# A change to a kernel

A Trainium2 kernel in Tile. Each change is traced through the code before it is run; then its result is given, and at the end why.

## The kernel

This version passes the check below. Parts that the changes do not touch are left out, as marked.

~~~python
from contextlib import ExitStack
import concourse.bass as bass
import concourse.tile as tile
from concourse import mybir
from concourse.masks import make_identity, make_upper_triangular
from concourse._compat import with_exitstack
F32 = mybir.dt.float32
I32 = mybir.dt.int32
U32 = mybir.dt.uint32
AF = mybir.ActivationFunctionType
ALU = mybir.AluOpType
AX = mybir.AxisListType
PSUM = bass.MemoryType.PSUM
P = 128
B, S, H = 4, 1024, 256
S2 = 154
HK = S2 // 2
NT = S // P
NC2 = H // P
NH, HD = 16, 16
EXB = 10
QW = 256
NG = NH // 4
MH, MD = 4, 64
MR = 31
VW = HD + 1
VP = NH * VW + 16
NE, D = 8, 512
NF = D // P
WE = 3 * NC2 * D
RW = H + 2
TILES = 72
CAUSAL_W = 0.7
META_W = (0.9 - 0.8) / 0.2 * 0.3
LN_EPS = 1e-5
def run(gen):
    for _ in gen:
        pass
@with_exitstack
def decoder_layer(ctx: ExitStack, tc: tile.TileContext, a, out):
    nc = tc.nc
    ctx.enter_context(nc.allow_non_contiguous_dma(reason="bias columns"))
    const = ctx.enter_context(tc.tile_pool(name="const", bufs=1))
    ypool = ctx.enter_context(tc.tile_pool(name="y", bufs=1))
    pbig = ctx.enter_context(tc.tile_pool(name="pbig", bufs=2, space=PSUM))
    pone = ctx.enter_context(tc.tile_pool(name="pone", bufs=3, space=PSUM))
    pacc = ctx.enter_context(tc.tile_pool(name="pacc", bufs=1, space=PSUM))
    def big():
        return pbig.tile([P, 2, 512], F32, tag="big", name="big")
    def small():
        return pone.tile([P, 512], F32, tag="one", name="one")
    def acc():
        return pacc.tile([P, 512], F32, tag="acc", name="acc")
    def flat(t):
        return t.rearrange("p a b -> p (a b)")
    xd = a["x"].rearrange("b (t p) d -> b p t d", p=P)
    od = out.rearrange("b (t p) d -> b p t d", p=P)
    ys = []
    def load_y(b):
        ys.append(ypool.tile([P, NT, H], F32, tag="y", name=f"y{b}", bufs=2))
        nc.sync.dma_start(ys[b], xd[b])
    load_y(0)
    ident = const.tile([P, P], F32, name="ident")
    make_identity(nc, ident)
    eps_t = const.tile([P, 1], F32, name="eps_t")
    nc.vector.memset(eps_t, LN_EPS)
    tiny_t = const.tile([P, 1], F32, name="tiny_t")
    nc.vector.memset(tiny_t, 1e-9)
    zero_t = const.tile([P, 1], F32, name="zero_t")
    nc.gpsimd.memset(zero_t, 0.0)
    prob = const.tile([P, B * NT, NE], F32, name="prob")
    gw = const.tile([P, NC2, NE], F32, name="gw")
    dram = ctx.enter_context(tc.tile_pool(name="dram", bufs=1, space=bass.MemoryType.DRAM))
    scratch = dram.tile([TILES * P, RW], F32, name="scratch")
    kept = [dram.tile([S, H], F32, name=f"kept{b}") for b in range(B - 2)]
    result = dram.tile([2 * B * S + TILES * P, H], F32, name="result")
    def iota(dst, pattern, base, per_partition):
        nc.gpsimd.iota(
            dst,
            pattern=pattern,
            base=base,
            channel_multiplier=per_partition,
            allow_small_or_imprecise_dtypes=True,
        )
    def ln_stats(y, t, mv, work):
        st = work.tile([P, nc.vector.BN_STATS_DIM], F32, tag="bnst", name="bnst", bufs=3)
        nc.vector.bn_stats(st, y[:, t, :])
        nc.vector.bn_aggr(mv[:, t, :], st)
    def ln_rstd(mv, work, lo, hi):
        n = hi - lo
        rstd = work.tile([P, NT], F32, tag="rstd", name="rstd", bufs=2)
        nc.scalar.activation(rstd[:, :n], mv[:, lo:hi, 1], AF.Sqrt, bias=eps_t)
        nc.vector.reciprocal(rstd[:, :n], rstd[:, :n])
        return rstd
    def ln_apply(y, t, mv, rstd, i):
        nc.vector.tensor_scalar(
            y[:, t, :], y[:, t, :], mv[:, t, 0:1], rstd[:, i : i + 1], ALU.subtract, ALU.mult
        )
    def transpose_tokens(dst, y, only=None):
        for c in range(NC2) if only is None else (only,):
            ps = big()
            for t in range(NT):
                nc.tensor.transpose(
                    ps[:, t // 4, (t % 4) * P : (t % 4 + 1) * P], y[:, t, c * P : (c + 1) * P], ident
                )
            nc.scalar.copy(dst[:, c, :], flat(ps))
    with tc.tile_pool(name="wA", bufs=1) as wA, tc.tile_pool(name="work", bufs=2) as work:
        def load_plain(name, src, n):
            t = wA.tile([P, src.shape[0] // P, n], F32, tag=name, name=name)
            nc.sync.dma_start(t, src.rearrange("(c p) n -> p c n", p=P))
            return t
        def load_head_cols(name, src):
            st = work.tile([P, NC2, H], F32, tag="ex", name="stage", bufs=EXB)
            nc.sync.dma_start(st, src.rearrange("(c p) n -> p c n", p=P))
            t = wA.tile([P, NC2, NH, 32], F32, tag=name, name=name)
            nc.gpsimd.memset(t, 0.0)
            for c in range(NC2):
                nc.gpsimd.tensor_copy(
                    t[:, c, :, 0:HD], st[:, c, :].rearrange("p (h d) -> p h d", d=HD)
                )
            return t.rearrange("p c h w -> p c (h w)")
        def load_head_bias(name, src):
            t = wA.tile([P, NG], F32, tag=name, name=name)
            nc.vector.memset(t, 0.0)
            v = src.rearrange("(g j d) -> j d g", j=4, d=HD)
            for j in range(4):
                nc.sync.dma_start(t[32 * j : 32 * j + HD, :], v[j])
            return t
        def load_cols(name, src):
            t = wA.tile([P, src.shape[0] // P], F32, tag=name, name=name)
            nc.sync.dma_start(t, src.rearrange("(c p) -> p c", p=P))
            return t
        def load_bcast(name, src):
            t = wA.tile([P, H], F32, tag=name, name=name)
            nc.sync.dma_start(t, src.unsqueeze(0).to_broadcast([P, H]))
            return t
        pads = work.tile([P, 2, S], F32, tag="ctok", name="pads", bufs=1)
        nc.vector.memset(pads[:, 0, :], 0.0)
        idv = ident.rearrange("p (j w) -> p j w", w=HD)
        last_of = const.tile([P, 1], F32, name="last_of")
        nc.vector.reduce_sum(last_of, idv[:, :, HD - 1], axis=AX.X)
        nc.vector.tensor_scalar(pads[:, 1, :], pads[:, 0, :], last_of, None, ALU.subtract)
        qkd = [dram.tile([NG * P, S], F32, name=n) for n in ("q_rows", "k_rows")]
        def rows_of(i, half, lo):
            return qkd[i].rearrange("(t h w) s -> t h w s", t=NC2, w=32)[half, :, lo : lo + HD, :]
        mxcol = []
        for i in range(2):
            m = wA.tile([P, 2, 4, 32], F32, name=f"mxcol_{i}")
            nc.gpsimd.memset(m, 0.0)
            mxcol.append(m)
        wq = load_plain("wq", a["L0_attn_Wq"], H)
        bq = load_cols("bq", a["L0_attn_bq"])
        cgs = work.tile([P, NC2, NH], F32, tag="cgs", name="cgs", bufs=1)
        nc.sync.dma_start(cgs, a["L0_attn_cg_W"].rearrange("(c p) h -> p c h", p=P))
        cgw = wA.tile([P, NC2, NH, HD], F32, tag="cgw", name="cgw")
        for c in range(NC2):
            nc.gpsimd.tensor_copy(cgw[:, c], cgs[:, c, :].unsqueeze(2).to_broadcast([P, NH, HD]))
        cgw = cgw.rearrange("p c h w -> p c (h w)")
        am = work.tile([18, NH], F32, tag="am", name="am", bufs=1)
        nc.sync.dma_start(am[0:16, :], a["L0_attn_am_W"])
        nc.sync.dma_start(am[16:17, :], a["L0_attn_am_b"].unsqueeze(0))
        nc.sync.dma_start(am[17:18, :], a["L0_attn_cg_b"].unsqueeze(0))
        amr = work.tile([18, NH, HD], F32, tag="ex", name="amr", bufs=EXB)
        nc.vector.tensor_copy(amr, am.unsqueeze(2).to_broadcast([18, NH, HD]))
        amr = amr.rearrange("p h w -> p (h w)")
        cons = work.tile([18, 1], F32, tag="cons", name="cons", bufs=1)
        nc.vector.memset(cons, 1.0)
        nc.sync.dma_start(cons[0:16, :], a["L0_attn_cons_vec"].unsqueeze(1))
        cgb = wA.tile([P, NC2], F32, tag="cgb", name="cgb")
        ps = small()
        for g in range(NC2):
            nc.tensor.matmul(
                ps[:, g : g + 1], amr[:, g * P : (g + 1) * P], cons, start=True, stop=True
            )
        nc.vector.tensor_scalar(cgb, ps[:, 0:NC2], 0.5, None, ALU.mult)
        wk = load_plain("wk", a["L0_attn_Wk"], H)
        bk = load_cols("bk", a["L0_attn_bk"])
        wv = load_plain("wv", a["L0_attn_Wv"], H)
        bv = load_bcast("bv", a["L0_attn_bv"])
        for i in range(2):
            for half in range(NC2):
                nc.sync.dma_start(rows_of(i, half, HD), pads[:, i, :])
        def load_mha(k, w_out):
            win = load_plain(k + "win", a[f"L0_attn_{k}_Win"], 3 * H)
            bin_ = a[f"L0_attn_{k}_bin"]
            mbq = load_cols(k + "bq", bin_[0:H])
            mbk = load_cols(k + "bk", bin_[H : 2 * H])
            mbv = load_bcast(k + "bv", bin_[2 * H : 3 * H])
            wout = load_plain(k + "wout", a[f"L0_attn_{k}_Wout"], H)
            bout = load_cols(k + "bout", a[f"L0_attn_{k}_bout"])
            nc.vector.tensor_scalar(bout, bout, w_out, None, ALU.mult)
            return win, mbq, mbk, mbv, wout, bout
        ca = load_mha("ca", CAUSAL_W)
        bo = load_bcast("bo", a["L0_attn_bo"])
        def ex_tile(shape, name):
            return work.tile(shape, F32, tag="ex", name=name, bufs=EXB)
        def biased(out, ps, bias, low):
            nc.vector.tensor_tensor_reduce(
                out=out,
                in0=ps,
                in1=bias,
                scale=-1.0,
                scalar=3.0e38,
                op0=ALU.add,
                op1=ALU.min,
                accum_out=low,
            )
        def qk_tile(name):
            return work.tile([P, S], F32, tag="qk", name=name, bufs=6)
        def project(w, lo, xT):
            ps = big()
            for tb in range(2):
                for c in range(NC2):
                    nc.tensor.matmul(
                        ps[:, tb, :],
                        w[:, c, lo : lo + P],
                        xT[:, c, tb * 512 : (tb + 1) * 512],
                        start=(c == 0),
                        stop=(c == NC2 - 1),
                    )
            return ps
        def values(xT, w, lo, bias, v, heads, d, pad):
            for t in range(NT):
                ps = small()
                for c in range(NC2):
                    nc.tensor.matmul(
                        ps[:, 0:H],
                        xT[:, c, t * P : (t + 1) * P],
                        w[:, c, lo : lo + H],
                        start=(c == 0),
                        stop=(c == NC2 - 1),
                    )
                n = heads * (d + pad)
                nc.vector.tensor_tensor(
                    v[:, t, 0:n].rearrange("p (h w) -> p h w", w=d + pad)[:, :, 0:d],
                    ps[:, 0:H].rearrange("p (h d) -> p h d", d=d),
                    bias.rearrange("p (h d) -> p h d", d=d),
                    ALU.add,
                )
                yield
        class Clock:
            def __init__(self):
                self.now, self.due = 0, []
            def later(self, n, fn):
                self.due.append((self.now + n, fn))
            def step(self):
                self.now += 1
                ready = [f for at, f in self.due if at <= self.now]
                self.due = [(at, f) for at, f in self.due if at > self.now]
                for f in ready:
                    f()
            def finish(self):
                while self.due:
                    self.step()
        def maxima_rows(mx, q):
            n = mx.shape[1]
            ps = small()
            for t in range(n):
                nc.tensor.transpose(
                    ps[:, t * P : (t + 1) * P], mx[:, t].rearrange("p j w -> p (j w)"), ident
                )
            nc.vector.tensor_tensor(q, ps[:, 0 : n * P], q, ALU.add)
        def divide(avs, g, t0, n, ctok):
            ps = small()
            for t in range(n):
                nc.tensor.transpose(ps[:, t * P : (t + 1) * P], avs[:, t * P : (t + 1) * P], ident)
            pv = ps[:, 0 : n * P].rearrange("p (t j w) -> p t j w", t=n, w=32)
            rs = work.tile([P, 4, 4], F32, tag="rs", name="rs")
# ... lines 269 to 276 left out
            )
        def to_features(ctok, dst, scale):
            for c in range(NC2):
                for half in range(2):
# ... lines 281 to 291 left out
        class Self:
            def __init__(self, xT, v, ctok):
                self.xT, self.v, self.ctok = xT, v, ctok
                self.clock = Clock()
                self.st = [{} for _ in range(NG)]
# ... lines 297 to 316 left out
            def load(self, g):
                for i, n in enumerate("qk"):
                    t = self.st[g][n] = qk_tile(n)
                    nc.sync.dma_start(t, qkd[i][g * P : (g + 1) * P, :])
            def maxima(self, n):
# ... lines 322 to 325 left out
                if s == 0:
                    st["mxp", part] = work.tile([P, 2, 2, 4], F32, tag="mxp", name="mxp")
# ... lines 328 to 340 left out
                if s == 7:
                    mx = mxcol[u % 2]
                    def rows():
                        nc.vector.tensor_tensor(
                            mx[:, :, :, MR], mxp[:, :, 0, :], mxp[:, :, 1, :], ALU.max
                        )
                        maxima_rows(mx, st["q"][:, part * QW : (part + 1) * QW])
                    self.clock.later(2, rows)
            def exponentials(self, n, alone):
# ... lines 350 to 378 left out
                if s in (3, 7):
                    def product():
# ... lines 381 to 392 left out
                        avs = work.tile([P, QW], F32, tag="avq", name="avq", bufs=3)
# ... lines 394 to 417 left out
        def mha_units(qk, v, weight, cx):
# ... lines 419 to 435 left out
            def exponentials(u, pss):
                t = u % NT
                if t % 4 == 0:
                    sums[u // 4] = work.tile([P, 4, 2], F32, tag="sums", name="sums", bufs=3)
                sm = sums[u // 4]
                nmx = work.tile([P, 2], F32, tag="nmx", name="nmx", bufs=3)
# ... lines 442 to 469 left out
            def product(u):
# ... lines 471 to 485 left out
                if t % 4 == 3:
                    avs = work.tile([P, 512], F32, tag="avs", name="avs")
                    nc.scalar.copy(avs, av)
                    sm = sums[u // 4]
                    rs = work.tile([P, 4, 2], F32, tag="rs2", name="rs2")
                    nc.vector.reciprocal(rs, sm)
                    rb = work.tile([P, 4, 2, MD], F32, tag="rb", name="rb", bufs=1)
# ... lines 493 to 516 left out
        def out_features(w, cx, c):
            ps = big()
            for tb in range(2):
                for pair in range(2):
                    nc.tensor.matmul(
                        ps[:, tb, :],
                        w[4][:, pair, c * P : (c + 1) * P],
                        cx[:, pair, tb * 512 : (tb + 1) * 512],
                        start=(pair == 0),
                        stop=(pair == 1),
                    )
            return ps
        class Cross:
            def __init__(self, xT, kx, vx, bias, ctok):
                self.xT, self.kx, self.vx, self.ctok = xT, kx, vx, ctok
                self.bias = bias
                self.clock = Clock()
                self.q, self.ex, self.pt = {}, {}, {}
            def project_q(self, g):
                q = self.q[g] = qk_tile("xq")
                qs = project(xwq, g * P, self.xT)
                nc.vector.tensor_scalar(
                    q, flat(qs), xbq[:, g : g + 1], HD**-0.5, ALU.add, ALU.mult
                )
            def scores(self, n):
# ... lines 542 to 556 left out
                mx = work.tile([P, 4], F32, tag="xmx", name="xmx", bufs=3)
# ... lines 558 to 592 left out
            def product(self, n):
# ... lines 594 to 606 left out
                avs = work.tile([P, QW], F32, tag="avq", name="avx", bufs=3)
                nc.scalar.copy(avs, av[:, 0:QW])
                self.clock.later(2, lambda: divide(avs, g, 2 * tp, 2, self.ctok))
        def close_sublayer(y, product):
            mv = work.tile([P, NT, nc.vector.BN_AGGR_DIM], F32, tag="mv", name="mv")
# ... lines 612 to 621 left out
            for t in range(NT):
                ln_apply(y, t, mv, rstd, t)
                if t % 2 == 1:
                    yield
        def add_bias(y, bias):
            for t in range(NT):
                nc.gpsimd.tensor_tensor(y[:, t, :], y[:, t, :], bias, ALU.add)
        lead = 12
        begun = {}
        def begin(b):
            y = ys[b]
            xT = work.tile([P, NC2, S], F32, tag="xT", name="xT", bufs=1)
# ... lines 634 to 636 left out
            v16 = work.tile([P, NT, VP], F32, tag="v16", name="v16", bufs=1)
# ... lines 638 to 643 left out
            v64 = work.tile([P, NT, H], F32, tag="v64", name="v64", bufs=1)
# ... lines 645 to 652 left out
        def end(b, cx4):
            y = ys[b]
            def cross_out(ps, tok):
                for c in range(NC2):
                    nc.tensor.matmul(
                        ps, cx4[:, c, tok], xwo[:, c, :], start=(c == 0), stop=(c == NC2 - 1)
                    )
            yield from close_sublayer(y, cross_out)
            x2T = work.tile([P, NC2, S], F32, tag="cm", name="x2T", bufs=1)
# ... lines 662 to 694 left out
        nds = wA.tile([P, 1], F32, tag="nds", name="nds")
        nc.sync.dma_start(nds, a["ds"].to_broadcast([P, 1]))
        nds2 = work.tile([P, 1], F32, tag="nds2", name="nds2", bufs=1)
# ... lines 698 to 700 left out
        for b in range(B):
            y = ys[b]
            bias = work.tile([P, NT, S2], F32, tag="bias", name="bias", bufs=1)
            nc.sync.dma_start(bias, a["fside_BxSxS2_0"][b].rearrange("(t p) k -> p t k", p=P))
            cn = work.tile([HK, 2, H], F32, tag="cn", name="cn", bufs=1)
            nc.sync.dma_start(cn, a["ctx_1024"][b].rearrange("(c p) d -> p c d", p=HK))
            sa, xT, v64 = begun[b]
            sa.ctok = ctok = work.tile([P, NT, H], F32, tag="ctok", name="ctok", bufs=1)
            total = 16 * 8
            caq = mha_project(ca, xT)
            qk = None
            units = None
            for n in range(total):
                g, s = divmod(n, 32)
                if n + lead < total:
                    sa.maxima(n + lead)
                sa.exponentials(n, n + lead >= total)
                if g < 3 and s == 4:
                    sa.load(g + 1)
                if g == 3 and s in (4, 9, 14, 19):
                    next(caq)
                if g == 3 and s == 20:
# ... lines 723 to 727 left out
                    cx2 = work.tile([P, NC2, S], F32, tag="cx", name="cx2", bufs=1)
                    units = mha_units(qk, v64, CAUSAL_W, cx2)
                if g == 3 and s in (24, 28):
                    next(units)
                if b == 0 and n == 40:
                    empty = work.tile([P, RW], F32, tag="rb", name="empty", bufs=1)
                    nc.gpsimd.memset(empty, 0.0)
                    nc.sync.dma_start(
                        scratch.rearrange("(t p) w -> p t w", p=P),
                        empty.unsqueeze(1).to_broadcast([P, TILES, RW]),
                    )
                next(behind, None)
                sa.clock.step()
            sa.clock.finish()
            cm = work.tile([P, NC2, S], F32, tag="cm", name="cm", bufs=1)
            fill = to_features(ctok, cm, 1.0 - CAUSAL_W)
            for _ in units:
                next(fill, None)
            for c in range(NC2):
                ps = out_features(ca, cx2, c)
                nc.vector.scalar_tensor_tensor(
                    cm[:, c, :], flat(ps), ca[5][:, c : c + 1], cm[:, c, :], ALU.add, ALU.add
                )
            v64m = work.tile([P, NT, H], F32, tag="v64", name="v64m", bufs=1)
            cx3 = work.tile([P, NC2, S], F32, tag="cx", name="cx3", bufs=1)
# ... lines 753 to 763 left out
            for c in range(NC2):
                nc.gpsimd.tensor_scalar(
                    cm[:, c, :], cm[:, c, :], 1.0 - META_W, mc[5][:, c : c + 1], ALU.mult, ALU.add
                )
            ahead = begin(b + 1) if b + 1 < B else iter(())
            for c in range(NC2):
                ps = out_features(mc, cx3, c)
                nc.vector.tensor_tensor(cm[:, c, :], flat(ps), cm[:, c, :], ALU.add)
                next(ahead, None)
            def self_out(ps, tok):
                for c in range(NC2):
                    nc.tensor.matmul(
                        ps, cm[:, c, tok], wo[:, c, :], start=(c == 0), stop=(c == NC2 - 1)
                    )
            for _ in close_sublayer(y, self_out):
                next(ahead, None)
            cT = work.tile([P, NC2, S2], F32, tag="cT", name="cT", bufs=1)
            ps = big()
            for c in range(NC2):
                for k in range(2):
                    nc.tensor.transpose(
                        ps[:, c, k * HK : (k + 1) * HK],
                        cn[:, k, c * P : (c + 1) * P],
                        ident[0:HK, 0:HK],
                    )
            nc.scalar.copy(cT, ps[:, :, 0:S2])
            kx = work.tile([P, NG, S2], F32, tag="kx", name="kx", bufs=1)
            ps = big()
# ... lines 792 to 800 left out
            for g in range(NG):
                nc.scalar.activation(
                    kx[:, g, :],
                    ps[:, g // 2, (g % 2) * S2 : (g % 2 + 1) * S2],
                    AF.Identity,
                    bias=xbk[:, g : g + 1],
                )
            vx = work.tile([HK, 2, VP], F32, tag="vx", name="vx", bufs=1)
            nc.gpsimd.memset(vx, 1.0)
            for k in range(2):
                ps = small()
                for c in range(NC2):
                    nc.tensor.matmul(
# ... lines 814 to 819 left out
                nc.vector.tensor_tensor(
                    vx[:, k, 0 : NH * VW].rearrange("p (h w) -> p h w", w=VW)[:, :, 0:HD],
                    ps[0:HK, 0:H].rearrange("p (h d) -> p h d", d=HD),
                    xbv[0:HK].rearrange("p (h d) -> p h d", d=HD),
                    ALU.add,
                )
            bf = bias.rearrange("p t k -> p (t k)")
            nc.scalar.activation(bf, bf, AF.Ln, bias=tiny_t)
            nc.vector.tensor_scalar(bf, bf, nds, None, ALU.mult)
            x1T = work.tile([P, NC2, S], F32, tag="cm", name="x1T", bufs=1)
            transpose_tokens(x1T, y)
            add_bias(y, xbo)
            xtok = work.tile([P, NT, H], F32, tag="ctok", name="xtok", bufs=1)
            xa = Cross(x1T, kx, vx, bias, xtok)
            xa.project_q(0)
            total = 4 * 8
            for n in range(total + 4):
                if n < total:
                    xa.scores(n)
                    if n % 8 == 3 and n // 8 < NG - 1:
                        xa.project_q(n // 8 + 1)
                if 2 <= n < total + 2:
                    xa.flip(n - 2)
                if n >= 4 and n % 2 == 1:
                    xa.product(n - 4)
                next(ahead, None)
                xa.clock.step()
            xa.clock.finish()
            cx4 = work.tile([P, NC2, S], F32, tag="cx", name="cx4", bufs=1)
            run(to_features(xtok, cx4, 1.0))
# ... lines 850 to 853 left out
    NTT = B * NT
    xp = ctx.enter_context(tc.tile_pool(name="route", bufs=1))
    fw = ctx.enter_context(tc.tile_pool(name="ffn", bufs=2))
    wctx = ctx.enter_context(ExitStack())
    wpool = wctx.enter_context(tc.tile_pool(name="wexp", bufs=1))
    for b in range(B - 2):
        ys[b] = xp.tile([P, NT, H], F32, name=f"y{b}again")
        nc.sync.dma_start(ys[b], kept[b].rearrange("(t p) d -> p t d", p=P))
    shw = fw.tile([P, WE], F32, tag="shw", name="shw", bufs=1)
    wall = wpool.tile([P, NE * WE], F32, name="wall")
    def load_weights(dst, sg, su, sd):
        for src, lo, n in ((sg, 0, NC2), (su, NC2 * D, NC2), (sd, 2 * NC2 * D, NF)):
            w = src.shape[-1]
            nc.sync.dma_start(
                dst[:, lo : lo + n * w].rearrange("p (c f) -> p c f", c=n),
                src.rearrange("(c p) f -> p c f", p=P),
            )
    load_weights(shw, a["L0_ffn_ws_gate"], a["L0_ffn_ws_up"], a["L0_ffn_ws_down"])
    for e in range(NE):
        load_weights(
            wall[:, e * WE : (e + 1) * WE],
            a["L0_ffn_w_gate"][e],
            a["L0_ffn_w_up"][e],
            a["L0_ffn_w_down"][e],
        )
    def rt(name, shape, dt=F32):
        return xp.tile(shape, dt, tag=name, name=name)
    def last(t):
        return t.unsqueeze(2).to_broadcast([P, NTT, NE])
    def k1(name, shape=(P, NTT, NE)):
        return fw.tile(list(shape), F32, tag="k1", name=name, bufs=8)
    steps = rt("steps", [P, NTT])
    tileno = fw.tile([1, TILES], F32, tag="hT", name="tileno")
    tail = rt("tail", [P, 2, NTT, 2])
    ob = k1("ob", (P, 2, P))
    ones, before = ob[:, 0, :], ob[:, 1, :]
    iota(steps, [[P, NTT]], 0, 0)
    iota(tileno, [[1, TILES]], 0, 0)
    own = rt("own", [P, TILES])
    iota(own, [[P, TILES]], 2 * B * S, 1)
    iota(tail[:, :, :, 0], [[B * S, 2], [P, NTT]], 0, 1)
    nc.gpsimd.memset(ones, 1.0)
    make_upper_triangular(nc, before, 1.0, diag=False)
    red = rt("red", [P, NTT])
    nc.vector.reduce_max(red, prob, axis=AX.X)
    nc.vector.tensor_tensor(prob, prob, last(red), ALU.subtract)
    nc.scalar.activation(prob, prob, AF.Exp)
    nc.vector.reduce_sum(red, prob, axis=AX.X)
    nc.vector.reciprocal(red, red)
    nc.vector.tensor_tensor(prob, prob, last(red), ALU.mult)
    rev = rt("rev", [P, NE])
    for e in range(NE):
        nc.vector.memset(rev[:, e : e + 1], float(NE - e))
    hot, tops = [], []
    for k in range(2):
        m = rt(f"m{k}", [P, NTT])
        oh = rt(f"oh{k}", [P, NTT, NE])
        nc.vector.reduce_max(m, prob, axis=AX.X)
        nc.vector.tensor_tensor(oh, prob, last(m), ALU.is_equal)
        nc.vector.tensor_tensor(oh, oh, rev.unsqueeze(1).to_broadcast([P, NTT, NE]), ALU.mult)
        nc.vector.reduce_max(red, oh, axis=AX.X)
        nc.vector.tensor_tensor(oh, oh, last(red), ALU.is_equal)
        if k == 0:
            nc.vector.scalar_tensor_tensor(prob, oh, -2.0, prob, ALU.mult, ALU.add)
        hot.append(oh)
        tops.append(m)
    both = k1("both")
    nc.vector.tensor_tensor(both, hot[0], hot[1], ALU.add)
    bf = both.rearrange("p t e -> p (t e)")
    ps = small()
    nc.tensor.matmul(ps[:, 0 : NTT * NE], ones, bf, start=True, stop=True)
    nc.tensor.matmul(ps[:, NTT * NE :], before, bf, start=True, stop=True)
    run0 = k1("run0")
    rank = k1("rank")
    nc.vector.tensor_copy(run0.rearrange("p t e -> p (t e)"), ps[:, 0 : NTT * NE])
    nc.vector.tensor_tensor(
        rank.rearrange("p t e -> p (t e)"),
        ps[:, NTT * NE :],
        run0.rearrange("p t e -> p (t e)"),
        ALU.subtract,
    )
    step, cur = 1, run0
    while step < NTT:
        nxt = k1(f"run{step}")
        nc.vector.tensor_copy(nxt[:, 0:step, :], cur[:, 0:step, :])
        nc.vector.tensor_tensor(nxt[:, step:, :], cur[:, step:, :], cur[:, : NTT - step, :], ALU.add)
        step, cur = 2 * step, nxt
    nc.vector.tensor_tensor(rank, rank, cur, ALU.add)
    cmp = k1("cmp", (P, NE, NTT))
    nc.vector.tensor_tensor(
        cmp,
        cur[:, NTT - 1, :].unsqueeze(2).to_broadcast([P, NE, NTT]),
        steps.unsqueeze(1).to_broadcast([P, NE, NTT]),
        ALU.is_gt,
    )
# ... lines 949 to 951 left out
    while step < NE:
        nxt = rt(f"nt{step}", [P, NE])
        nc.vector.tensor_copy(nxt[:, 0:step], upto[:, 0:step])
        nc.vector.tensor_tensor(nxt[:, step:], upto[:, step:], upto[:, : NE - step], ALU.add)
        step, upto = 2 * step, nxt
    first = rt("first", [P, NE])
    nc.vector.tensor_tensor(first, upto, nt0, ALU.subtract)
    nc.vector.tensor_scalar(first, first, float(P), None, ALU.mult)
    nc.vector.tensor_tensor(rank, rank, first.unsqueeze(1).to_broadcast([P, NTT, NE]), ALU.add)
    place = rt("place", [P, 2, NTT], U32)
    for k in range(2):
        mine = k1("mine")
        nc.vector.tensor_tensor(mine, hot[k], rank, ALU.mult)
        nc.vector.reduce_sum(red, mine, axis=AX.X)
        nc.vector.tensor_copy(place[:, k, :], red)
        nc.vector.scalar_tensor_tensor(
            tail[:, k, :, 0], tail[:, k, :, 0], -2.0 * B * S, red, ALU.add, ALU.subtract
        )
    owner = fw.tile([1, TILES, NE], F32, tag="hT", name="owner")
    nc.vector.tensor_tensor(
        owner,
        upto[0:1].unsqueeze(1).to_broadcast([1, TILES, NE]),
        tileno.unsqueeze(2).to_broadcast([1, TILES, NE]),
        ALU.is_le,
    )
    eoff = rt("eoff", [1, TILES])
    nc.vector.reduce_sum(eoff, owner, axis=AX.X)
    nc.vector.tensor_scalar(eoff, eoff, float(NE - 1), float(WE), ALU.min, ALU.mult)
    eint = rt("eint", [1, TILES], I32)
    nc.vector.tensor_copy(eint, eoff)
    nc.vector.tensor_tensor(red, tops[0], tops[1], ALU.add)
    nc.vector.tensor_scalar(red, red, 1e-20, None, ALU.add)
    nc.vector.reciprocal(red, red)
    for k in range(2):
        nc.vector.tensor_tensor(tail[:, k, :, 1], tops[k], red, ALU.mult)
    def send(b):
        for t in range(0, NT, 2):
            for k in range(2):
                st = fw.tile([P, 2, RW], F32, tag="st", name="st", bufs=2)
                g0 = b * NT + t
                nc.gpsimd.tensor_copy(st[:, :, 0:H], ys[b][:, t : t + 2, :])
                nc.gpsimd.tensor_copy(st[:, :, H:RW], tail[:, k, g0 : g0 + 2, :])
                for i in range(2):
                    ins = nc.gpsimd.indirect_dma_start(
                        out=scratch[:, :],
                        out_offset=bass.IndirectOffsetOnAxis(
                            ap=place[:, k, g0 + i : g0 + i + 1], axis=0
                        ),
                        in_=st[:, i, :],
                        in_offset=None,
                    )
                    tc.declare_no_dep(ins.ins, group="send", reason="places are unique")
                    tc.add_to_no_dep_group("send", ins.ins)
    res = [None] * B
    def shared(b):
        x2T = fw.tile([P, NC2, S], F32, tag="x2T", name="x2T", bufs=1)
        transpose_tokens(x2T, ys[b])
        if b != 1 and b != B - 1:
            res[b] = fw.tile([P, NT, H], F32, tag="res", name="res")
        else:
            res[b] = ys[b]
        def down(tb, hid):
            for tp in range(2):
                ps = small()
                for i in range(2):
                    tok = 2 * tp + i
                    for f in range(NF):
                        nc.tensor.matmul(
                            ps[:, i * H : (i + 1) * H],
                            hid[:, f, tok * P : (tok + 1) * P],
                            shw[:, 2 * NC2 * D + f * H : 2 * NC2 * D + (f + 1) * H],
                            start=(f == 0),
                            stop=(f == NF - 1),
                        )
                t0 = tb * 4 + 2 * tp
                nc.vector.tensor_tensor(
                    res[b][:, t0 : t0 + 2, :].rearrange("p t d -> p (t d)"),
                    ps,
                    ys[b][:, t0 : t0 + 2, :].rearrange("p t d -> p (t d)"),
                    ALU.add,
                )
        pend = None
        for tb in range(2):
            hid = fw.tile([P, NF, 512], F32, tag="hid", name="hid")
            for f in range(NF):
                ps = big()
                for i in range(2):
                    for c in range(NC2):
                        lo = (i * NC2 + c) * D + f * P
                        nc.tensor.matmul(
                            ps[:, i, :],
                            shw[:, lo : lo + P],
                            x2T[:, c, tb * 512 : (tb + 1) * 512],
                            start=(c == 0),
                            stop=(c == NC2 - 1),
                        )
                sl = fw.tile([P, 512], F32, tag="sl", name="sl", bufs=2)
                nc.scalar.activation(sl, ps[:, 0, :], AF.Silu)
                nc.vector.tensor_tensor(hid[:, f, :], ps[:, 1, :], sl, ALU.mult)
            if pend:
                down(*pend)
            pend = (tb, hid)
        down(*pend)
    xts, hids, offs = {}, {}, {}
    def fetch(i):
        xg = k1("xg", (P, RW))
        nc.sync.dma_start(xg, scratch[i * P : (i + 1) * P, :])
        to = fw.tile([P, 1], U32, tag="to", name="to", bufs=5)
        by = fw.tile([P, 1], F32, tag="by", name="by", bufs=5)
        at = fw.tile([P, 1], F32, tag="at", name="at", bufs=5)
        nc.gpsimd.tensor_tensor(at, xg[:, H : H + 1], own[:, i : i + 1], ALU.add)
        nc.gpsimd.tensor_copy(to, at)
        nc.gpsimd.tensor_copy(by, xg[:, H + 1 : H + 2])
        ps = small()
        for c in range(NC2):
            nc.tensor.transpose(ps[:, c * P : (c + 1) * P], xg[:, c * P : (c + 1) * P], ident)
        xt = k1("xt", (P, NC2 * P))
        nc.scalar.copy(xt, ps[:, 0 : NC2 * P])
        xts[i] = xt, to, by
    def hidden(i):
        if i % 4 == 0:
            _, vals = nc.values_load_multi_w_load_instructions(
                eint[0:1, i : i + 4],
                engines=[mybir.EngineType.PE],
                min_val=0,
                max_val=(NE - 1) * WE,
                skip_runtime_bounds_check_because="a minimum on the chip bounds it",
            )
            for j in range(4):
                offs[i + j] = vals[j]
        off = offs.pop(i)
        xt = xts[i][0]
        ps = big()
        for g in range(2):
            for c in range(NC2):
                nc.tensor.matmul(
                    ps[:, g, :],
                    xt[:, c * P : (c + 1) * P],
                    wall[:, bass.ds(off + (g * NC2 + c) * D, D)],
                    start=(c == 0),
                    stop=(c == NC2 - 1),
                )
        sl = fw.tile([P, D], F32, tag="sl", name="slr", bufs=2)
        nc.scalar.activation(sl, ps[:, 0, :], AF.Silu)
        hid = fw.tile([P, D], F32, tag="hid", name="hidr")
        nc.vector.tensor_tensor(hid, ps[:, 1, :], sl, ALU.mult)
        hids[i] = hid, off
    def down(i):
        hid, off = hids.pop(i)
        ps = small()
        for f in range(NF):
            nc.tensor.transpose(ps[:, f * P : (f + 1) * P], hid[:, f * P : (f + 1) * P], ident)
        hT = fw.tile([P, D], F32, tag="hT", name="hT")
        nc.vector.tensor_copy(hT, ps)
        po = acc()
        for f in range(NF):
            nc.tensor.matmul(
                po[:, 0:H],
                hT[:, f * P : (f + 1) * P],
                wall[:, bass.ds(off + 2 * NC2 * D + f * H, H)],
                start=(f == 0),
                stop=(f == NF - 1),
            )
        yo = k1("yo", (P, H))
        _, to, by = xts.pop(i)
        nc.scalar.activation(yo, po[:, 0:H], AF.Copy, scale=by)
        ins = nc.gpsimd.indirect_dma_start(
            out=result[:, :],
            out_offset=bass.IndirectOffsetOnAxis(ap=to, axis=0),
            in_=yo,
            in_offset=None,
        )
        tc.declare_no_dep(ins.ins, group="back", reason="rows are unique")
        tc.add_to_no_dep_group("back", ins.ins)
    for b in (2, 0, 1, 3):
        send(b)
    for b in (2, 0, 1):
        shared(b)
    fetch(0)
    fetch(1)
    for i in range(TILES + 1):
        if i + 2 < TILES:
            fetch(i + 2)
        if i < TILES:
            hidden(i)
        if i > 0:
            down(i - 1)
    wctx.close()
    back = ctx.enter_context(tc.tile_pool(name="back", bufs=1))
    routed = []
    for b in range(B):
        for k in range(2):
            r = back.tile([P, NT, H], F32, name=f"r{b}{k}")
            lo = k * B * S + b * S
            nc.sync.dma_start(r, result[lo : lo + S, :].rearrange("(t p) d -> p t d", p=P))
            routed.append(r)
    shared(B - 1)
    def finish(b):
        y = res[b]
        nc.gpsimd.tensor_tensor(routed[2 * b], routed[2 * b], routed[2 * b + 1], ALU.add)
        nc.vector.tensor_tensor(y, y, routed[2 * b], ALU.add)
        mv = fw.tile([P, NT, nc.vector.BN_AGGR_DIM], F32, tag="mv", name="mv")
        for t in range(NT):
            ln_stats(y, t, mv, fw)
        rstd = ln_rstd(mv, fw, 0, NT)
        off = fw.tile([P, NT], F32, tag="off", name="off")
        nc.vector.scalar_tensor_tensor(off, mv[:, :, 0], -1.0, rstd, ALU.mult, ALU.mult)
        for t in range(NT):
            nc.scalar.activation(
                y[:, t, :], y[:, t, :], AF.Identity, bias=off[:, t : t + 1], scale=rstd[:, t : t + 1]
            )
            if t % 4 == 3:
                nc.sync.dma_start(od[b][:, t - 3 : t + 1, :], y[:, t - 3 : t + 1, :])
    for b in range(B):
        finish(b)
_TRANSPOSED = {"xWqT": "L0_xattn_Wq", "xWkT": "L0_xattn_Wk", "xWvT": "L0_xattn_Wv", "xWoT": "L0_xattn_Wo"}
def kernel(**inputs):
    import numpy as np
    import concourse.bacc as bacc
    from concourse.bass_utils import run_bass_kernel_spmd
    host = {k: np.asarray(v) for k, v in inputs.items()}
    for new, old in _TRANSPOSED.items():
        host[new] = host.pop(old).T
    host["ds"] = host.pop("L0_xattn_distance_scaling").reshape(1, 1)
    nc = bacc.Bacc("TRN2", target_bir_lowering=False, num_devices=1)
    arrays, aps = {}, {}
    for name, v in host.items():
        v = np.ascontiguousarray(v)
        arrays[f"in_{name}_dram"] = v
        aps[name] = nc.dram_tensor(
            f"in_{name}_dram", v.shape, mybir.dt.from_np(v.dtype), kind="ExternalInput"
        ).ap()
    out = nc.dram_tensor("out_dram", (B, S, H), F32, kind="ExternalOutput").ap()
    with tile.TileContext(nc) as tc:
        decoder_layer(tc, aps, out)
    r = run_bass_kernel_spmd(nc, [arrays], core_ids=[0])
    return r.results[0]["out_dram"]
~~~

## The check

Each version is built for the chip and then run in the instruction-level simulator with its race detector on. The run must end, and the outputs must be finite and agree with the reference within bounds. A version can fail by a data race, a semaphore race, a deadlock, NaN or inf, wrong values, a read of memory that it has not written, or a refusal by the build. The simulator fills memory that was never written with NaN and refuses most reads of bytes that still belong to an earlier tile. Tile gives a tile its slot at its first write; tiles of one tag take their slots in the order in which the code first writes them, while other ready work may be reordered; a deadlock over slots is found when the kernel is built.

## Change 1, to the kernel above

~~~diff
--- before.py
+++ after.py
@@ -883,7 +883,7 @@
     def k1(name, shape=(P, NTT, NE)):
         return fw.tile(list(shape), F32, tag="k1", name=name, bufs=8)
     steps = rt("steps", [P, NTT])
-    tileno = fw.tile([1, TILES], F32, tag="hT", name="tileno")
+    tileno = fw.tile([1, TILES], F32, tag="sl", name="tileno")
     tail = rt("tail", [P, 2, NTT, 2])
     ob = k1("ob", (P, 2, P))
     ones, before = ob[:, 0, :], ob[:, 1, :]
@@ -967,7 +967,7 @@
         nc.vector.scalar_tensor_tensor(
             tail[:, k, :, 0], tail[:, k, :, 0], -2.0 * B * S, red, ALU.add, ALU.subtract
         )
-    owner = fw.tile([1, TILES, NE], F32, tag="hT", name="owner")
+    owner = fw.tile([1, TILES, NE], F32, tag="sl", name="owner")
     nc.vector.tensor_tensor(
         owner,
         upto[0:1].unsqueeze(1).to_broadcast([1, TILES, NE]),
@@ -987,10 +987,10 @@
     def send(b):
         for t in range(0, NT, 2):
             for k in range(2):
-                st = fw.tile([P, 2, RW], F32, tag="st", name="st", bufs=2)
+                st = fw.tile([P, 2, RW], F32, tag="st", name="st", bufs=4)
                 g0 = b * NT + t
-                nc.gpsimd.tensor_copy(st[:, :, 0:H], ys[b][:, t : t + 2, :])
-                nc.gpsimd.tensor_copy(st[:, :, H:RW], tail[:, k, g0 : g0 + 2, :])
+                nc.scalar.copy(st[:, :, 0:H], ys[b][:, t : t + 2, :])
+                nc.vector.tensor_copy(st[:, :, H:RW], tail[:, k, g0 : g0 + 2, :])
                 for i in range(2):
                     ins = nc.gpsimd.indirect_dma_start(
                         out=scratch[:, :],
@@ -1082,15 +1082,16 @@
         off = offs.pop(i)
         xt = xts[i][0]
         ps = big()
-        for g in range(2):
-            for c in range(NC2):
-                nc.tensor.matmul(
-                    ps[:, g, :],
-                    xt[:, c * P : (c + 1) * P],
-                    wall[:, bass.ds(off + (g * NC2 + c) * D, D)],
-                    start=(c == 0),
-                    stop=(c == NC2 - 1),
-                )
+        for f in range(NF):
+            for g in range(2):
+                for c in range(NC2):
+                    nc.tensor.matmul(
+                        ps[:, g, f * P : (f + 1) * P],
+                        wall[:, bass.ds(off + (g * NC2 + c) * D + f * P, P)],
+                        xt[:, c * P : (c + 1) * P],
+                        start=(c == 0),
+                        stop=(c == NC2 - 1),
+                    )
         sl = fw.tile([P, D], F32, tag="sl", name="slr", bufs=2)
         nc.scalar.activation(sl, ps[:, 0, :], AF.Silu)
         hid = fw.tile([P, D], F32, tag="hid", name="hidr")
@@ -1098,16 +1099,11 @@
         hids[i] = hid, off
     def down(i):
         hid, off = hids.pop(i)
-        ps = small()
-        for f in range(NF):
-            nc.tensor.transpose(ps[:, f * P : (f + 1) * P], hid[:, f * P : (f + 1) * P], ident)
-        hT = fw.tile([P, D], F32, tag="hT", name="hT")
-        nc.vector.tensor_copy(hT, ps)
         po = acc()
         for f in range(NF):
             nc.tensor.matmul(
                 po[:, 0:H],
-                hT[:, f * P : (f + 1) * P],
+                hid[:, f * P : (f + 1) * P],
                 wall[:, bass.ds(off + 2 * NC2 * D + f * H, H)],
                 start=(f == 0),
                 stop=(f == NF - 1),
~~~

### Trace

1. Hunks in order.
   - `tileno`: pool `fw`, tag "hT" to "sl", shape [1, 72].
   - `owner`: tag "hT" to "sl", shape [1, 72, 8].
   - `send`: tag "st" goes from 2 to 4 slots; the body copy moves from GpSimd to ScalarE, the tail copy from GpSimd to VectorE.
   - `hidden`: the stationary operand is now a 128-column slice of `wall`, the moving operand is `xt`; outputs are 128-column pieces of the two banks of `big()`.
   - `down(i)`: four transposes, one `small()` bank, tile `hT` and its copy are removed; `hid` becomes the stationary operand directly.

2. Tag "sl". The writers in code order are `iota(tileno, ...)`, the `owner` comparison, then `sl` in `shared`, then `slr` in `hidden`. With two slots (the pool default, equal to `bufs=2` at the other uses), `tileno` takes one and `owner` the other. Can `owner` block on `tileno`? No, there are two slots. The first `sl` needs the `tileno` slot; its last reader is the `owner` comparison. The second needs the `owner` slot; its last reader is `reduce_sum(eoff, owner, ...)`. Neither reader depends on any `sl`, so there is no cycle. `owner` is 72*8*4 = 2304 bytes, so the slots grow from 2048 to 2304.

3. Space. Tag "hT" had 2 slots of 2304 = 4608, now gone. "sl" grows by 512. "st" is 2*258*4 = 2064 per slot, padded to 2080, so two more slots add 4160. Net: +64 bytes per partition. The total while `wall` is open, each tile padded to 32 bytes:
   - const: 512 + 3*32 + 1024 + 64 + 32 = 1728. `y`: 2*8192 = 16384.
   - route: two `again` tiles 16384; steps 128, tail 512, own 288, red 128, rev 32, m 256, oh 2048, five small expert tiles 160 (`nt0` is taken as one, its allocation being in lines left out), place 256, eoff and eint 576. Sum 20768.
   - `fw`: shw 12288; k1 8*1056 = 8448; sl 4608; st 8320; x2T 8192; res 16384; hid 16384; to, by, at 480; bnst 96; rstd 64; mv 128; off 64. Sum 75456.
   - `wall`: 24576*4 = 98304.
   Total 1728 + 16384 + 20768 + 75456 + 98304 = 212640. The Trainium skill's SBUF page gives 224 KiB less 16 KiB scratch, about 208 KiB, that is about 212,800 bytes. That leaves about 200 bytes: close, but it fits. The `back` pool opens after `wctx.close()`, with 8*8192 = 65536 in place of 98304.

4. `send`, first trip b=2, t=0, k=0: `nc.scalar.copy(st[:, :, 0:H], ys[b][:, t : t + 2, :])` writes columns 0..255 of two rows; `nc.vector.tensor_copy(st[:, :, H:RW], tail[:, k, g0 : g0 + 2, :])` with g0 = 16 writes columns 256..257, shape [P, 2, 2] on both sides. Together every byte of `st` is written before the two `indirect_dma_start` read rows i = 0 and 1. A middle trip, b=0, t=4, k=1, has g0=4; the last, b=3, t=6, k=1, has g0=30, reading 30..31 of 32.

5. Do the scatters wait on both writers? Formerly the writers and the issuing queue were one engine. Now the DMA on the GpSimd queue reads bytes from ScalarE and VectorE. `declare_no_dep(..., group="send", ...)` is followed by `add_to_no_dep_group("send", ins.ins)`, and only the DMA instructions join that group; the copies do not. So the read-after-write edges from both copies remain and Tile emits cross-engine waits.

6. Slot reuse of "st": the fifth `st` takes the first slot. Its release depends on all accessors, here two copies and two DMAs, so the ScalarE and VectorE writes wait for DMA completion rather than issue. Cycle check: the ScalarE copy waits for a release, the release for DMAs, the DMAs for the copies of an older `st`, and those for older slots. The chain ends at `st` 0. The source `ys[1]` and `ys[3]` are later overwritten in place by `shared`; the ScalarE read is an ordinary tracked access, so the write waits. The tail index is an integer in fp32 moved by a VectorE copy, which stays exact at magnitudes up to a few thousand.

7. Operands in `hidden`. `wall[:, bass.ds(off + (g * NC2 + c) * D + f * P, P)]` is [128, 128], within the stationary limit of 128 columns; `xt[:, c * P : (c + 1) * P]` is [128, 128] moving. Output `ps[:, g, f * P : (f + 1) * P]` is [128, 128] fp32 inside bank g. Largest start: 21504 + 3*512 + 3*128 = 23424, end 23552, below 24576. Is a register-held start legal as stationary? The passing kernel uses it for the moving operand on the same engine, with `engines=[mybir.EngineType.PE]` covering both roles; the Trainium skill does not say anything against it. This is builder behaviour and stays a small uncertainty.

8. Meaning. `load_weights` lays gate at lo=0 as block c of D columns, with partition p = input feature c*128+p; up starts at NC2*D = 1024. For g=1, c=1, f=2 the slice starts at off + 1536 + 256, which is up weights, input block 1, hidden columns 256..383. `xt` block c holds input features on partitions and tokens on columns. `lhsT.T @ rhs` gives hidden unit on partition, token on column. Contraction is over the right axis.

9. Accumulation flags. Order per bank 0: f=0 c=0 start, c=1 stop; then bank 1; then f=1 in bank 0 with start again. Does the second start damage columns 0..127? The Trainium skill's PSUM page says that `first_mm` clears bits of the whole bank, not data, and the f=0 group is already closed at c=1. The f=1 pair then sets and adds on columns 128..255. All 512 columns of both banks are written by f=3, before Silu reads `ps[:, 0, :]`.

10. `hid` is `ps[:, 1, :]` times `sl`, column f*128+tok, partition = hidden unit within block f. `down` uses `hid[:, f * P : (f + 1) * P]` as stationary (K = hidden unit, M = token) against `wall[:, bass.ds(off + 2 * NC2 * D + f * H, H)]`, whose partition p is row f*128+p of the down matrix by `"(c p) f -> p c f"`. The product is [token, H], the same layout that `yo` with per-token `scale=by` needs. The removed transpose was the one now done by the operand swap.

11. Lifetimes. `hid` has two slots; at trip i `hidden(i)` writes hid i while hid i-1 is live, and hid i-2 was released by the matmuls of `down(i-2)` in the prior trip. At i=0 the slots come from the last two `hid` of `shared(1)`, whose `down` matmuls precede. At i=72 only `down(71)` runs. The removed `small()` use takes nothing from other users of its three slots. `acc()` is one bank, released by the `yo` activation, as `down(i-1)` precedes `down(i)`.

12. Weighing. No fault follows from any hunk. The riskiest access is the swapped fp32 matmul in `hidden`, closed by the weight layout in `load_weights` and by the order of c inside each (f, g). The remaining doubts are about 200 bytes of room and the builder's handling of a dynamic stationary slice with more distinct offsets. The forecast is a pass.

Verdict before the run: it passes the check (chance of passing: 84 in 100).

### Result

The version was refused by the build.

~~~text
AssertionError: a register-held lhsT / LDWEIGHTS address is not supported with float32 operands
  line 1182, in kernel: decoder_layer(tc, aps, out)
  line 1132, in decoder_layer: hidden(i)
  line 1088, in hidden: nc.tensor.matmul(
~~~

## Trying a fix

The message refuses a float32 `lhsT` whose address is held in a register; line 1088 is the `nc.tensor.matmul` in `hidden`. Step 7 raised this question and dismissed it wrongly: the passing kernel gave `wall[:, bass.ds(off + ...)]` only as the moving operand. The change put that slice second, as `lhsT`, and `off` comes from `eint` at run time. In `down` the stationary `hid` has a fixed address and `wall` stays moving, so that place is sound. A repair must supply gate and up weights at a fixed address. One VectorE copy of 2 * NC2 * D = 2048 columns per tile does so. The one slot of tag "x2T" holds exactly 2048 columns and is idle between `shared(1)` and `shared(B - 1)`, so both the swap and the removal of the transposes stay.

~~~diff
--- before.py
+++ after.py
@@ -1073,5 +1073,5 @@
             _, vals = nc.values_load_multi_w_load_instructions(
                 eint[0:1, i : i + 4],
-                engines=[mybir.EngineType.PE],
+                engines=[mybir.EngineType.PE, mybir.EngineType.DVE],
                 min_val=0,
                 max_val=(NE - 1) * WE,
@@ -1082,11 +1082,14 @@
         off = offs.pop(i)
         xt = xts[i][0]
+        wgu = fw.tile([P, 2 * NC2 * D], F32, tag="x2T", name="wgu", bufs=1)
+        nc.vector.tensor_copy(wgu, wall[:, bass.ds(off, 2 * NC2 * D)])
         ps = big()
         for f in range(NF):
             for g in range(2):
                 for c in range(NC2):
+                    lo = (g * NC2 + c) * D + f * P
                     nc.tensor.matmul(
                         ps[:, g, f * P : (f + 1) * P],
-                        wall[:, bass.ds(off + (g * NC2 + c) * D + f * P, P)],
+                        wgu[:, lo : lo + P],
                         xt[:, c * P : (c + 1) * P],
                         start=(c == 0),
~~~

Every stationary operand now has a fixed address; the register is used in the VectorE read and in the moving operand of `down`. The copy ends at 21504 + 2048 = 23552 of 24576 columns at most. `wgu` needs no new bytes, and its next copy waits only for earlier matmuls, so no cycle arises. The risks are the offset load for two engines and the roughly 200 bytes of room from step 3, which the early refusal left untested. Chance of passing: 80 in 100.

The patched version passed the check.

The run confirms that the fixed-address copy `wgu` cures the refusal; the patched version was not run on a chip. It also shows that the two-engine offset load builds and that the space suffices. "waits only for earlier matmuls" is too narrow: a copy also waits for the load of `off`. Given up: with one slot, a tile's copy cannot overlap the previous tile's `hidden` matmuls. "A repair must supply gate and up weights at a fixed address" holds only while the swap and the float32 operands are kept: with `xt` stationary and `wall` moving again, as in the kernel above, the refused address would be gone too. "dismissed it wrongly" is too strong, since step 7 kept "a small uncertainty".

## Why change 1 failed

The deciding rule is the build's own, stated in its assertion: it concerns role, dtype and addressing together. `wall` is declared `wpool.tile([P, NE * WE], F32, name="wall")`, and that tile itself was accepted at a run-time offset. Before the change the statically addressed `xt` stood as the stationary operand in `hidden`, and `hT` in `down`; that order protected these lines.

On a chip. The build refuses this version, so no program exists and nothing reaches a chip.

The trace in hindsight. Step 7 answered its question with "The passing kernel uses it for the moving operand on the same engine, with `engines=[mybir.EngineType.PE]` covering both roles". That engine list says only who loads the register. It does not show that a stationary address may be held in it. Step 12 then carried the matter as a remaining doubt. Its "No fault follows from any hunk" is false, and neither the weight layout nor the order of c, by which it calls the swapped matmul "closed", bears on how the address is held. Comparing the operand roles would have marked this slice as the one use without a precedent among the printed matmuls.

Step 6 says "magnitudes up to a few thousand". The value is token index plus 4096 times k, minus 8192, minus a place, so its magnitude is bounded only by about 17,400 with places below 9216. It is still exact in fp32. The slot and space sums of steps 2 and 3 recount correctly from the printed lines, given `nt0` as step 3 takes it and the BN dimensions, which are not printed. The patched version adds no bytes to that sum, and its pass bears out that the room suffices.

To carry over. When a matmul's operands are swapped, check the role, dtype and addressing of each together: a float32 slice at a register-held offset that builds as the moving operand is refused as `lhsT`.
